# A change to a kernel

A Trainium2 kernel in raw Bass. Each change is traced through the code before it is run; then its result is given, and at the end why.

## The inputs

From the reference program:

~~~python
kernel_name = 'mk_lm_tower_d1_tok_ids512_r4_1aec15'
~~~

The reference program's inputs, by name, type and shape:

~~~text
x: int32 [8, 256]
fside_BSS_pre_trace: float32 [8, 256, 256]
fside_BSS_post_trace: float32 [8, 256, 256]
fside_BSS_attention: float32 [8, 256, 256]
L0_tok_latent_pre_weight: float32 [1, 256, 256]
L0_tok_latent_post_weight: float32 [1, 256, 256]
L0_tok_latent_pre_tau_s: float32 [1, 256, 256]
L0_tok_latent_post_tau_s: float32 [1, 256, 256]
L0_tok_v_w: float32 [128, 256]
L0_tok_v_b: float32 [128]
L0_attn_W_qkvb: float32 [1544, 128]
L0_attn_W_o: float32 [128, 512]
L0_attn_ln_g: float32 [128]
L0_attn_ln_b: float32 [128]
L0_ffn_and_w1: float32 [160, 160]
L0_ffn_and_b1: float32 [160]
L0_ffn_and_w2: float32 [160, 160]
L0_ffn_and_b2: float32 [160]
L0_ffn_or_w1: float32 [160, 160]
L0_ffn_or_b1: float32 [160]
L0_ffn_or_w2: float32 [160, 160]
L0_ffn_or_b2: float32 [160]
L0_ffn_xor_w1: float32 [160, 160]
L0_ffn_xor_b1: float32 [160]
L0_ffn_xor_w2: float32 [160, 160]
L0_ffn_xor_b2: float32 [160]
~~~

## The kernel

This version passes the check below. Parts that the changes do not touch are left out, as marked.

~~~python
from contextlib import ExitStack
import numpy as np
import concourse.bass as bass
from concourse import mybir
F32 = mybir.dt.float32
I32 = mybir.dt.int32
ALU = mybir.AluOpType
ACT = mybir.ActivationFunctionType
AX_X = mybir.AxisListType.X
P = 128
STEPS = 8
NEUR = 256
E = 128
HEADS, DH = 8, 64
NT = STEPS * NEUR // P
NPT = P // STEPS
HALVES = NEUR // P
SB = 2
CH = STEPS // SB
FEAT = 2 * 2 * DH
XW = 2 * DH + 2
QW = 4
NQ = P // 32
COMP = 2 * HEADS * STEPS + 3 * HEADS
OFF_SUM, OFF_BETA = 2 * HEADS * STEPS, 2 * HEADS * STEPS + 2 * HEADS
GE = 160
HID = 3 * GE
GIN = 8
DT = 0.001
EPS = 1e-5
ROUND = 12582912.0
C_ID, C_M16, C_M4, C_CAUS, C_RAMP, C_IOTA, C_STRI = 0, 128, 144, 148, 212, 276, 292
C_ALL = 356
PAIRS = NT // 2
ROWS_AHEAD = 4
GROUPS = NT // 4
BACK_LINKS = 24
def av(t, off, *dims, parts=P, p0=0):
    a = t[:]
    step = a.ap[0][0]
    return bass.AP(a.tensor, a.offset + p0 * step + off, [[step, parts]] + [list(d) for d in dims])
def build(nc, spk_rows, spk_cols, pre, post, att, wpre, wpost, tpre, tpost, vwT, vb, wqkvT, woT, lng, lnb,
          w1, w2, b2, consts, out):
    ctx = ExitStack()
    with ctx:
        def sb(name, shape, dt=F32):
            return ctx.enter_context(nc.sbuf_tensor(name, shape, dt))
        def sem(name):
            return ctx.enter_context(nc.semaphore(name))
        cst = sb("cst", [P, C_ALL])
        X = sb("X", [P, 2, 2 * HEADS * XW])
# ... lines 52 to 60 left out
        F = sb("F", [P, 2, 2 * HEADS * FEAT])
# ... lines 62 to 69 left out
        gam = sb("gam", [P, E])
# ... lines 71 to 74 left out
        hb_tok = sb("hb_tok", [P, NT * E])
# ... lines 76 to 78 left out
        mv = sb("mv", [P, 2, 4, 2])
        veps = sb("veps", [P, 2, 4])
        rstd = sb("rstd", [P, 2, 4])
        mhalf = sb("mhalf", [P, 4])
        xs = sb("xs", [P, 2, P])
        FT = sb("FT", [P, HEADS, 2, 2, P])
# ... lines 85 to 90 left out
        gn = sb("gn", [P, STEPS * HEADS * STEPS])
        an = sb("an", [P, STEPS * HEADS * STEPS])
        inv = sb("inv", [P, STEPS * HEADS * STEPS])
        prod = sb("prod", [P, HEADS * STEPS * STEPS])
        nn = sb("nn", [P, STEPS * HEADS * STEPS])
        den = sb("den", [P, STEPS * HEADS])
        wc = sb("wc", [P, STEPS * HEADS * STEPS])
# ... lines 98 to 101 left out
        vs = F_flat[:, 0:2048].rearrange("p (w u n) -> p w u n", w=2, u=2)
        oT = F_flat[:, 2048:4096].rearrange("p (w u c t) -> p w u c t", w=2, u=2, c=4)
        junk = F_flat[:, 4096:4096 + 12 * GE].rearrange("p (n e) -> p n e", e=GE)
        xa = sb("xa", [P, 2 * E])
        xn = sb("xn", [P, 2 * E])
        h2 = sb("h2", [P, 2, 2 * E])
        z = sb("z", [P, 2, 2 * E])
        fin = sb("fin", [P, 2, 2 * E])
        bits = sb("bits", [P, 2 * 64])
        top = sb("top", [P, 8])
        rem = sb("rem", [P, 8])
        U = sb("U", [P, 2, 2, GIN])
        UT = sb("UT", [GIN, 2, 2, P])
        w1s = sb("w1s", [GIN, 2, HID])
        w2s = sb("w2s", [P, HID])
        b2s = sb("b2s", [P, 3])
        opm = sb("opm", [P, 2, 2, 3])
        nop = sb("nop", [P, 2, 3])
        anyop = sb("anyop", [P, 2])
        act2 = sb("act2", [P, 2, 2])
        y = sb("y", [P, 12])
        res = sb("res", [P, 4])
        hot = sb("hot", [P, 64])
        comp_d = nc.dram_tensor("comp_scratch", (NT * P, COMP), F32, kind="Internal").ap()
        w_d = nc.dram_tensor("w_scratch", (NT * P, HEADS * STEPS), F32, kind="Internal").ap()
        pqk = ctx.enter_context(nc.psum_tensor("pqk", [P, 1024], F32))
        pv = ctx.enter_context(nc.psum_tensor("pv", [P, 512], F32))
        ptr = ctx.enter_context(nc.psum_tensor("ptr", [P, 2, 512], F32))
        pgr = ctx.enter_context(nc.psum_tensor("pgr", [P, 2, 512], F32))
        pms = ctx.enter_context(nc.psum_tensor("pms", [P, 512], F32))
        ident = cst[:, C_ID:C_ID + P]
        pback = [pms, pv]
        phid = [pqk[:], pgr[:].rearrange("p u n -> p (u n)")]
# ... lines 135 to 139 left out
        s_dve = sem("vector_step")
# ... lines 141 to 155 left out
        s_bvar, s_brstd = sem("back_variance"), sem("back_rstd")
        s_u, s_ut, s_uts = sem("mlp_in_ready"), sem("mlp_in_transposed"), sem("mlp_in_evacuated")
        s_hid, s_mlp = sem("hidden_ready"), sem("hidden_used")
        s_res, s_out = sem("result_ready"), [sem("result_stored0"), sem("result_stored1")]
        s_settled = sem("wait_carried")
        block = ctx.enter_context(nc.Block())
        def settled(eng):
            eng.sem_inc(s_settled, 1)
        @block.sync
        def _(sp):
            for credit_of, n in ((s_anew, 2), (s_atr, 2), (s_aev, 2), (s_hev, 2), (s_htr, 2), (s_htok, 2), (s_v, 2),
                                 (s_relu, 1), (s_vev, 1), (s_f, 32), (s_ftr, 16), (s_fev, 2), (s_comp, 2),
                                 (s_cout[0], 16), (s_cout[1], 16), (s_hb, 1), (s_xT, 1),
                                 (s_oT, 3), (s_y, 3), (s_oTs, 2), (s_wexp, 3), (s_xa, 2), (s_hid, 3), (s_ut, 2),
                                 (s_uts, 2), (s_mlp, 2), (s_out[0], 32), (s_out[1], 32)):
                sp.sem_inc(credit_of, n)
            sp.dma_start(lat[:, 2, :], tpre.rearrange("(f p) j -> p f j", p=P)).then_inc(s_tau, 16)
            sp.dma_start(lat[:, 3, :], tpost.rearrange("(f p) j -> p f j", p=P)).then_inc(s_tau, 16)
# ... lines 174 to 183 left out
            def store_blocks(t, u):
                sp.wait_ge(s_comp, t + (1 + 2))
                settled(sp)
                sp.wait_ge(s_vev, t + (1 + 1))
                settled(sp)
                sp.dma_start(comp_d[bass.ds(t * P, P), :], comp[:, u, :]).then_inc(s_cout[u], 16)
            def by_neuron(dram, hf):
                return dram[hf * (NT * P // 2):(hf + 1) * (NT * P // 2), :].rearrange("(p s) c -> p (s c)", s=STEPS)
            for hf in range(HALVES):
# ... lines 193 to 199 left out
                sp.dma_start(cc[:], by_neuron(comp_d, hf)).then_inc(s_cin, 16)
            def store_mix_weights(hf):
                sp.wait_ge(s_wc, hf + 1)
                sp.dma_start(by_neuron(w_d, hf), wc[:]).then_inc(s_wout, 16)
                sp.wait_ge(s_wout, 16 * (hf + 1))
            def load(p, w):
                sp.wait_ge(s_wexp, p * 2 + 1)
                settled(sp)
                sp.wait_ge(s_oT, p * 2 + 1)
                settled(sp)
                for u in range(2):
                    sp.dma_start(wt[:, w, u, :], w_d[bass.ds((p * 2 + u) * P, P), :]).then_inc(s_bload[w], 16)
                    sp.dma_start(vs[:, w, u, :], av(vst, (p * 2 + u) * 512, [1, 512])).then_inc(s_bload[w], 16)
            def store(p, w):
                sp.wait_ge(s_res, p + 1)
                settled(sp)
                for u in range(2):
                    sp.dma_start(out[:, bass.ds((p * 2 + u) * NPT, NPT), :].rearrange("t i e -> i t e"),
                                 fin[:, w, u * E:(u + 1) * E]).then_inc(s_out[w], 16)
            sp.wait_ge(s_f, 32 + 16 * NT)
            sp.wait_ge(s_ftr, 16 + 8 * NT)
            store_mix_weights(0)
            for p in range(3):
                load(p, p % 2)
            for p in range(PAIRS):
                if p + 3 == PAIRS // 2:
                    store_mix_weights(1)
                if p + 3 < PAIRS:
                    load(p + 3, (p + 3) % 2)
                store(p, p % 2)
            for w in range(2):
                sp.wait_ge(s_out[w], 32 + 16 * PAIRS)
        @block.gpsimd
        def _(pool):
            pool.dma_start(spk_i, spk_rows.partition_broadcast(P)).then_inc(s_spk, 16)
            pool.dma_start(col_i[:], spk_cols.rearrange("(f p) b -> p f b", p=P)).then_inc(s_spk, 16)
            pool.dma_start(cst[:], consts).then_inc(s_cst, 16)
            pool.dma_start(vw[:], vwT.rearrange("(c p) e -> p c e", p=P)).then_inc(s_w, 16)
            pool.dma_start(vbias[:], vb).then_inc(s_w, 16)
            pool.dma_start(wqkv[:], wqkvT).then_inc(s_w, 16)
            pool.dma_start(wo[:], woT.rearrange("(c p) e -> p c e", p=P)).then_inc(s_w, 16)
            pool.dma_start(gam[:], lng.partition_broadcast(P)).then_inc(s_w, 16)
            pool.dma_start(bet[:], lnb.partition_broadcast(P)).then_inc(s_w, 16)
            pool.dma_start(w1s[:], w1.rearrange("r k n -> k r n")).then_inc(s_w, 16)
            pool.dma_start(w2s[:], w2.partition_broadcast(P)).then_inc(s_w, 16)
            pool.dma_start(b2s[:], b2.partition_broadcast(P)).then_inc(s_w, 16)
            pool.wait_ge(s_lat, 1)
            with pool.Fori(0, HALVES) as hf:
# ... lines 248 to 266 left out
            with pool.Fori(0, 2) as m:
                g0 = m * 2
                for u in range(2):
                    pool.wait_ge(s_var, g0 + (u + 1))
                    nc.gpsimd.tensor_tensor(rstd[:, u, :], veps[:, u, :], mhalf[:], ALU.pow).then_inc(s_rstd, 1)
                    nc.gpsimd.tensor_tensor(av(hb_tok, (g0 + u) * 512, [E, 4], [1, E]),
                                            h_st[:, u, :].rearrange("p (t e) -> p t e", e=E),
                                            av(bet, 0, [0, 4], [1, E]), ALU.add).then_inc(s_hb, 1)
            def expand(p, w, u):
                if u == 0:
                    pool.wait_ge(s_bload[w], (p - w) * 32 + 64)
                    pool.wait_ge(s_oT, p * 2 + 1)
                nc.gpsimd.tensor_tensor(wexp[:, w, u].rearrange("p h (i t) -> p h i t", t=STEPS),
                                        av(wt, (2 * w + u) * 64, [STEPS, HEADS], [0, NPT], [1, STEPS]),
                                        av(cst, C_M16, [0, HEADS], [1, NPT], [0, STEPS]),
                                        ALU.mult).then_inc(s_wexp, 1)
            def power(p, n):
                pool.wait_ge(s_bvar, p * 2 + (n + 1))
                nc.gpsimd.tensor_tensor(rstd[:, n, 0:2], veps[:, n, 0:2], mhalf[:, 0:2], ALU.pow).then_inc(s_brstd, 1)
            for p in range(2):
                expand(p, p, 0)
# ... lines 288 to 299 left out
        def _(act):
# ... lines 301 to 315 left out
            def evacuate_h(g):
                act.wait_ge(s_hmm, g + 1)
                act.wait_ge(s_htr, g + 1)
                nc.scalar.activation(hT[:, g % 2, :], pgr[:, g % 2, :], ACT.Identity,
                                     bias=vbias[:]).then_inc(s_hev, 1)
            def keep_x(g):
                u = g % 2
                act.wait_ge(s_x, g + 1)
                nc.scalar.activation(av(x_tok, g * 512, [1, 512]), x_st[:, u, :], ACT.Copy)
                act.wait_ge(s_xtr, g + 1)
                nc.scalar.activation(av(xT, g * 512, [1, 512]), pqk[:, u * 512:(u + 1) * 512],
                                     ACT.Copy).then_inc(s_xT, 1)
# ... lines 328 to 332 left out
            def stage(t, u):
                act.wait_ge(s_v, t + 1)
                nc.scalar.activation(xs[:, u, :], av(xT, t * P, [1, P]), ACT.Copy).then_inc(s_xs, 1)
            def evacuate_qkv(t, u):
# ... lines 337 to 352 left out
                yield
            def evacuate_features(t, between=iter(())):
                for h in range(HEADS):
                    act.wait_ge(s_ftr, t * 8 + (16 + h + 1))
                    nc.scalar.activation(FT[:, h].rearrange("p r q t -> p (r q t)"), ptr[:, h % 2, :],
                                         ACT.Copy).then_inc(s_fev, 1)
                    next(between, None)
# ... lines 360 to 371 left out
            def evacuate_out(p, w):
                for u in range(2):
                    act.wait_ge(s_oT, p * 2 + (u + 1 + 3))
                    act.wait_ge(s_y, p * 2 + 1)
                    nc.scalar.activation(oT[:, w, u].rearrange("p c t -> p (c t)"), ptr[:, u, :],
                                         ACT.Copy).then_inc(s_oTs, 1)
            def evacuate_mlp_in(p, w):
                act.wait_ge(s_ut, p + (1 + 2))
                act.wait_ge(s_hid, p * 2 + 1)
                nc.scalar.activation(UT[:, w].rearrange("k u t -> k (u t)"), pback[w][0:GIN, 2 * P:4 * P],
                                     ACT.Copy).then_inc(s_uts, 1)
            evacuate_out(0, 0)
            with act.Fori(0, PAIRS // 2 - 1) as m:
# ... lines 385 to 390 left out
        @block.vector
        def _(dve):
            count = [0, 0]
            def link(ins):
                ins.then_inc(s_dve, 1)
                count[1] += 1
                dve.wait_ge(s_dve, count[0] + count[1])
            nc.vector.memset(mhalf[:], -0.5)
            nc.vector.memset(U[:], 1.0)
            dve.wait_ge(s_spk, 32)
# ... lines 401 to 405 left out
            link(nc.vector.tensor_scalar(lat[:, 0:2, :], lat[:, 0:2, :], DT, None, ALU.mult))
            nc.vector.memset(rstd[:], 0.0).then_inc(s_lat, 1)
            before = count[1]
            with dve.Fori(0, HALVES) as hf:
                for k in range(CH):
# ... lines 411 to 414 left out
                    dve.wait_ge(s_pre, c + 1)
                    def halves(out_, in0, col, in1, in0_fixed=None, op=ALU.add):
                        for b in range(SB):
                            js = slice(b * NEUR, (b + 1) * NEUR)
                            last = nc.vector.scalar_tensor_tensor(
                                out_[:, js], in0_fixed if in0_fixed is not None else in0[:, js],
                                av(col, hf * STEPS + SB * k + b, [1, 1]), in1[:, js], ALU.mult, op)
                        return last
# ... lines 423 to 434 left out
            def h_statistics(g):
                u = g % 2
                dve.wait_ge(s_htr, g + (1 + 2))
                dve.wait_ge(s_hb, max(g, 1))
                nc.vector.tensor_copy(h_st[:, u, :], ptr[:, u, :])
                for t in range(4):
# ... lines 441 to 445 left out
                link(last)
                nc.vector.tensor_scalar(veps[:, u, :], mv[:, u, :, 1], EPS, None, ALU.add).then_inc(s_var, 1)
            def h_normalise(g):
                u = g % 2
                dve.wait_ge(s_rstd, g + 1)
                dve.wait_ge(s_xT, max(g, 1))
                for t in range(4):
                    last = nc.vector.tensor_scalar(x_st[:, u, t * E:(t + 1) * E], h_st[:, u, t * E:(t + 1) * E],
                                                   mv[:, u, t, 0:1], rstd[:, u, t:t + 1], ALU.subtract, ALU.mult)
                last.then_inc(s_x, 1)
# ... lines 456 to 460 left out
            def features(t, u):
                dve.wait_ge(s_relu, t + (1 + 1))
                dve.wait_ge(s_ftr, t * 8 + 8)
                dve.wait_ge(s_cout[u], (t - u) * 8 + 16)
                for j in range(2 * HEADS):
                    base = u * 2 * HEADS * XW + j * XW
                    nc.vector.scalar_tensor_tensor(
                        F[:, u, j * FEAT:(j + 1) * FEAT].rearrange("p (r d) -> p r d", r=2),
                        av(X, base + 2, [0, 2], [1, 2 * DH]), 1.0, av(X, base, [1, 2], [1, 2 * DH]),
                        ALU.mult, ALU.mult,
                        accum_out=comp[:, u, OFF_SUM + j:OFF_SUM + j + 1]).then_inc(s_f, 1)
            def blocks(t, u):
                dve.wait_ge(s_comp, t + 2)
                dve.wait_ge(s_gram, t + 1)
                link(nc.vector.tensor_tensor(gmask[:].rearrange("p (j i t) -> p j i t", i=QW, t=STEPS),
                                             pgr[:, u, :].rearrange("p (j i t) -> p j i t", i=QW, t=STEPS),
                                             av(cst, C_M4, [0, 2 * HEADS], [1, QW], [0, STEPS]), ALU.mult))
                nc.vector.tensor_reduce(comp[:, u, 0:OFF_SUM].rearrange("p (j t) -> p j t", t=STEPS),
                                        av(gmask, 0, [32, 2 * HEADS], [1, STEPS], [STEPS, QW]), AX_X,
                                        ALU.add).then_inc(s_comp, 1)
            T3 = STEPS * HEADS
            def solve_setup(hf):
                if hf:
                    dve.wait_ge(s_wc, hf)
                nc.vector.memset(nn[:], 0.0)
                link(nc.vector.memset(inv[:], 0.0))
                nc.vector.memset(av(inv, 0, [65, STEPS], [8, HEADS]), 1.0)
                dve.wait_ge(s_cin, hf * 16 + 16)
                ccv = cc[:].rearrange("p (s c) -> p s c", c=COMP)
                nc.vector.reciprocal(rsum[:], ccv[:, :, OFF_SUM:OFF_BETA])
                link(nc.vector.tensor_scalar(beta[:], ccv[:, :, OFF_BETA:COMP], 1.0, None, ALU.add))
                rk = av(rsum, 0, [0, STEPS], [2, HEADS], [2 * HEADS, STEPS])
                gv = gn[:].rearrange("p (t h s) -> p t h s", t=STEPS, h=HEADS)
                an_v = an[:].rearrange("p (t h s) -> p t h s", t=STEPS, h=HEADS)
                nc.vector.reciprocal(beta[:], beta[:])
                nc.vector.tensor_tensor(gv, av(cc, 0, [1, STEPS], [16, HEADS], [COMP, STEPS]), rk, ALU.mult)
                link(nc.vector.tensor_tensor(an_v, av(cc, 8, [1, STEPS], [16, HEADS], [COMP, STEPS]), rk, ALU.mult))
                nc.vector.tensor_tensor(bk[:], beta[:], av(rsum, 0, [2 * HEADS, STEPS], [2, HEADS]),
                                        ALU.mult).then_inc(s_cused, 1)
                link(nc.vector.tensor_tensor(an_v, an_v, av(rsum, 1, [2 * HEADS, STEPS], [2, HEADS], [0, STEPS]),
                                             ALU.mult))
                nc.vector.tensor_tensor(gv, gv, av(bk, 0, [HEADS, STEPS], [1, HEADS], [0, STEPS]), ALU.mult)
                link(nc.vector.tensor_tensor(an_v, an_v, av(cst, C_CAUS, [STEPS, STEPS], [0, HEADS], [1, STEPS]),
                                             ALU.mult))
                link(nc.vector.tensor_tensor(gv, gv, av(cst, C_STRI, [STEPS, STEPS], [0, HEADS], [1, STEPS]),
                                             ALU.mult))
                nc.vector.memset(av(gn, 0, [65, STEPS], [8, HEADS]), -1.0)
                link(nc.vector.tensor_reduce(den[:], an[:].rearrange("p (a s) -> p a s", s=STEPS), AX_X, ALU.add))
                link(nc.vector.tensor_scalar(den[:], den[:], EPS, None, ALU.add))
                link(nc.vector.reciprocal(den[:], den[:]))
                link(nc.vector.tensor_scalar(den[:], den[:], float(DH) ** -0.5, None, ALU.mult))
            def row(dst, coef, t, n, negate):
                pr_ = av(prod, 0, [n * n, HEADS], [n, n], [1, n])
                link(nc.vector.tensor_tensor(pr_, av(inv, 0, [8, HEADS], [1, n], [T3, n]),
                                             av(coef, t * T3, [8, HEADS], [0, n], [1, n]), ALU.mult))
                link(nc.vector.tensor_reduce(av(dst, t * T3, [8, HEADS], [1, n]), pr_, AX_X, ALU.add,
                                             negate=negate))
            def solve_rows(t, n):
                row(inv, gn, t, n, True)
                row(nn, an, t, n, False)
            def solve_end(hf):
                if hf:
                    dve.wait_ge(s_wout, 16 * hf)
                link(nc.vector.tensor_tensor(nn[:].rearrange("p (a u) -> p a u", u=STEPS),
                                             nn[:].rearrange("p (a u) -> p a u", u=STEPS),
                                             av(den, 0, [1, STEPS * HEADS], [0, STEPS]), ALU.mult))
                nc.vector.tensor_tensor(wc[:].rearrange("p (u h t) -> p u h t", u=STEPS, h=HEADS),
                                        av(nn, 0, [1, STEPS], [8, HEADS], [T3, STEPS]),
                                        av(beta, 0, [HEADS, STEPS], [1, HEADS], [0, STEPS]),
                                        ALU.mult).then_inc(s_wc, 1)
            def looped(passes, links):
                assert count[1] - before == links, count[1] - before
                count[:] = [0, before + passes * links]
            HT = NT // 2
# ... lines 535 to 545 left out
            solve_setup(0)
            before = count[1]
            with dve.Fori(0, HT // 2 - 1) as m:
                count[0] = m * 10
                for u in range(2):
                    features(m * 2 + (HT + 2 + u), u)
                    blocks(m * 2 + (HT + 1 + u), 1 - u)
                    solve_rows(m * 2 + u, STEPS)
            looped(HT // 2 - 1, 10)
            blocks(NT - 1, 1)
            for t in range(STEPS - 2, STEPS):
                solve_rows(t, t + 1)
            solve_end(0)
            def w2v(t):
                return t.rearrange("p (u e) -> p u e", u=2)
            def stats(src, n):
                for u in range(2):
                    last = nc.vector.bn_stats(stat[:, u, :], src[:, u * E:(u + 1) * E])
                link(last)
                settled(dve)
                for u in range(2):
                    last = nc.vector.bn_aggr(mv[:, n, u, :], stat[:, u, :])
                link(last)
                nc.vector.tensor_scalar(veps[:, n, 0:2], mv[:, n, 0:2, 1], EPS, None, ALU.add).then_inc(s_bvar, 1)
            def normalise(src, dst, p, n):
                dve.wait_ge(s_brstd, p * 2 + (n + 1))
                for u in range(2):
                    last = nc.vector.tensor_scalar(dst[:, u * E:(u + 1) * E], src[:, u * E:(u + 1) * E],
                                                   mv[:, n, u, 0:1], rstd[:, n, u:u + 1], ALU.subtract, ALU.mult)
                link(last)
            def residual(p, w):
                dve.wait_ge(s_y, p * 2 + (2 + 3))
                nc.vector.tensor_tensor(xa[:], av(x_tok, p * 2 * E, [1, 2 * E]), pback[w][:, 0:2 * E],
                                        ALU.add).then_inc(s_xa, 1)
                dve.wait_ge(s_xa, p + (1 + 2))
                stats(xa, 0)
            def second_norm(p, w):
                normalise(xa, xn, p, 0)
                link(nc.vector.tensor_tensor(w2v(xn[:]), w2v(xn[:]), av(gam, 0, [0, 2], [1, E]), ALU.mult))
                link(nc.vector.tensor_tensor(h2[:, w], xn[:], av(hb_tok, p * 2 * E, [1, 2 * E]), ALU.add))
                stats(h2[:, w], 1)
            def mlp_inputs(p, w):
                normalise(h2[:, w], z[:, w], p, 1)
                zw = w * 2 * E
                link(nc.vector.scalar_tensor_tensor(w2v(bits[:]), av(z, zw + 16, [E, 2], [1, 64]), 0.5,
                                                    av(cst, C_RAMP, [0, 2], [1, 64]), ALU.is_gt, ALU.mult))
                link(nc.vector.tensor_reduce(top[:], bits[:].rearrange("p (n b) -> p n b", b=16), AX_X, ALU.max))
                link(nc.vector.tensor_scalar(rem[:], top[:], -1.0, 16.0, ALU.mult, ALU.add))
                dve.wait_ge(s_ut, p + 1)
                nc.vector.scalar_tensor_tensor(U[:, w, :, 0:4], top[:].rearrange("p (u n) -> p u n", u=2), 0.0,
                                               rem[:].rearrange("p (u n) -> p u n", u=2), ALU.is_gt, ALU.mult)
                nc.vector.tensor_copy(U[:, w, :, 4:7], av(z, zw + 1, [E, 2], [1, 3])).then_inc(s_u, 1)
                om = opm[:, w]
                link(nc.vector.tensor_scalar(om, av(z, zw + 1, [E, 2], [1, 3]), 0.5, None, ALU.is_gt))
                nc.vector.tensor_reduce(anyop[:], om, AX_X, ALU.max)
                link(nc.vector.tensor_scalar(nop[:], om, -1.0, 1.0, ALU.mult, ALU.add))
                nc.vector.tensor_tensor(om[:, :, 1], om[:, :, 1], nop[:, :, 0], ALU.mult)
                nc.vector.tensor_tensor(om[:, :, 2], nop[:, :, 0], nop[:, :, 1], ALU.mult)
                link(nc.vector.tensor_scalar(act2[:, w], av(z, zw, [E, 2]), 0.5, 2.0, ALU.is_ge, ALU.mult))
                link(nc.vector.tensor_tensor(act2[:, w], act2[:, w], anyop[:], ALU.mult))
            def second_layer(p, u):
                dve.wait_ge(s_hid, p * 2 + (u + 1 + 3))
                for r in range(2):
                    for op in range(3):
                        last = nc.vector.scalar_tensor_tensor(
                            junk[:, u * 6 + r * 3 + op, :], phid[u][:, r * 512 + op * GE:r * 512 + (op + 1) * GE], 0.0,
                            w2s[:, op * GE:(op + 1) * GE], ALU.max, ALU.mult,
                            accum_out=y[:, u * 6 + r * 3 + op:u * 6 + r * 3 + op + 1])
                last.then_inc(s_mlp, 1)
            def finish(p, w):
                zw = w * 2 * E
                dve.wait_ge(s_mlp, p * 2 + (2 + 2))
                link(nc.vector.tensor_tensor(y[:].rearrange("p (a o) -> p a o", o=3),
                                             y[:].rearrange("p (a o) -> p a o", o=3),
                                             av(b2s, 0, [0, 4], [1, 3]), ALU.add))
                link(nc.vector.tensor_tensor(y[:].rearrange("p (u r o) -> p u r o", r=2, o=3),
                                             y[:].rearrange("p (u r o) -> p u r o", r=2, o=3),
                                             av(opm, w * 6, [3, 2], [0, 2], [1, 3]), ALU.mult))
                link(nc.vector.tensor_reduce(res[:], y[:].rearrange("p (a o) -> p a o", o=3), AX_X, ALU.add))
                link(nc.vector.tensor_scalar(res[:], res[:], -1.0, 16.0, ALU.max, ALU.min))
                link(nc.vector.tensor_scalar(res[:], res[:], ROUND, ROUND, ALU.add, ALU.subtract))
                link(nc.vector.tensor_scalar(res[:], res[:], 0.0, 15.0, ALU.max, ALU.min))
                link(nc.vector.tensor_tensor(hot[:].rearrange("p (a k) -> p a k", k=16),
                                             av(cst, C_IOTA, [0, 4], [1, 16]), av(res, 0, [1, 4], [0, 16]),
                                             ALU.is_equal))
                link(nc.vector.tensor_tensor(w2v(hot[:]), w2v(hot[:]), av(act2, w * 2, [1, 2], [0, 32]), ALU.mult))
                zo = av(z, zw + 80, [E, 2], [1, 32])
                link(nc.vector.tensor_tensor(zo, zo, w2v(hot[:]), ALU.add))
                dve.wait_ge(s_out[w], (p - w) * 16 + 32)
                nc.vector.tensor_tensor(fin[:, w], h2[:, w], z[:, w], ALU.add).then_inc(s_res, 1)
            def back_and_finish(p, w):
                residual(p, w)
                second_layer(p - 1, 0)
                second_norm(p, w)
                second_layer(p - 1, 1)
                mlp_inputs(p, w)
                finish(p - 1, 1 - w)
            solve_setup(1)
            rows = iter(range(STEPS))
            for n in range(ROWS_AHEAD):
                t = next(rows)
                solve_rows(t, t + 1)
            residual(0, 0)
            second_norm(0, 0)
            mlp_inputs(0, 0)
            for p in range(1, 3):
                for n in range((STEPS - ROWS_AHEAD) // 2):
                    t = next(rows)
                    solve_rows(t, t + 1)
                if p == 2:
                    solve_end(1)
                back_and_finish(p, p % 2)
            before = count[1]
            with dve.Fori(0, PAIRS // 2 - 2) as m:
                count[0] = m * (2 * BACK_LINKS)
                for w in range(2):
                    back_and_finish(m * 2 + (w + 3), 1 - w)
            looped(PAIRS // 2 - 2, 2 * BACK_LINKS)
            back_and_finish(PAIRS - 1, 1)
            for u in range(2):
                second_layer(PAIRS - 1, u)
            finish(PAIRS - 1, 1)
        @block.tensor
        def _(pe):
            mm, tr = nc.tensor.matmul, nc.tensor.transpose
# ... lines 671 to 681 left out
            def h_product(g):
                pe.wait_ge(s_hev, g + 1)
                for c in range(2):
                    last = mm(pgr[:, g % 2, :], vw[:, c, :], av(attT, g * 512 + c * NEUR * STEPS, [1, 512]),
                              start=(c == 0), stop=(c == 1))
                last.then_inc(s_hmm, 1)
            def h_transpose(g):
                pe.wait_ge(s_hev, g + (1 + 2))
                pe.wait_ge(s_htok, g + 1)
                for t in range(4):
                    last = tr(ptr[:, g % 2, t * P:(t + 1) * P], hT[:, g % 2, t * P:(t + 1) * P], ident)
                last.then_inc(s_htr, 1)
            def x_transpose(g):
                u = g % 2
                pe.wait_ge(s_x, g + 1)
                pe.wait_ge(s_xT, max(g, 1))
                for t in range(4):
                    last = tr(pqk[:, u * 512 + t * P:u * 512 + (t + 1) * P], x_st[:, u, t * P:(t + 1) * P], ident)
                last.then_inc(s_xtr, 1)
# ... lines 701 to 708 left out
            def project(t, u):
# ... lines 710 to 716 left out
                mm(pv[:], xs[:, u, :], wqkv[:, 1024:1536], start=True, stop=True)
                mm(pms[:, 0:HEADS], xs[:, u, :], wqkv[:, 1536:1544], start=True, stop=True).then_inc(s_v, 1)
            def gram(t, u, h):
                pe.wait_ge(s_fev, t * 8 + (h + 1 + 2))
# ... lines 721 to 728 left out
            def transpose_head(t, u, h):
# ... lines 730 to 735 left out
                last.then_inc(s_ftr, 1)
            def front(t, u, first=False, last=False):
                transpose_head(t, u, 0)
                if not last:
                    project(t + 1, 1 - u)
                if not first:
                    gram(t - 1, 1 - u, HEADS - 1)
                for h in range(1, HEADS):
                    transpose_head(t, u, h)
                    gram(t, u, h - 1)
# ... lines 746 to 752 left out
            def mix_values(p, w):
# ... lines 754 to 761 left out
                pe.wait_ge(s_xa, p + 1)
                pe.wait_ge(s_uts, p + 1)
                for u in range(2):
                    pe.wait_ge(s_oTs, p * 2 + (u + 1 + 2))
# ... lines 766 to 769 left out
            def first_layer(p, w):
                pe.wait_ge(s_u, p + 1)
                for u in range(2):
                    last = mm(pback[w][0:GIN, (2 + u) * P:(3 + u) * P], U[:, w, u, :], ident, start=True, stop=True)
                last.then_inc(s_ut, 1)
                pe.wait_ge(s_uts, p + (1 + 2))
                for u in range(2):
                    pe.wait_ge(s_mlp, p * 2 + (u + 1))
                    for r in range(2):
                        last = mm(phid[u][:, r * 512:r * 512 + HID], UT[:, w, u, :], w1s[:, r, :], start=True, stop=True)
                    last.then_inc(s_hid, 1)
            mix_values(0, 0)
            with pe.Fori(0, PAIRS // 2 - 1) as m:
# ... lines 783 to 788 left out
def constants():
# ... lines 790 to 797 left out
    c[:, C_RAMP:C_RAMP + 64] = np.tile(16 - np.arange(16), 4)
    c[:, C_IOTA:C_IOTA + 16] = np.arange(16)
    return c
def kernel(**inputs):
# ... lines 802 to 827 left out
    args = [nc.dram_tensor(k, v.shape, mybir.dt.from_np(v.dtype), kind="ExternalInput").ap()
            for k, v in arrays.items()]
    out = nc.dram_tensor("out", (STEPS, NEUR, E), F32, kind="ExternalOutput").ap()
# ... lines 831 to 833 left out
~~~

## The check

Each version is built for the chip and then run in the instruction-level simulator with its race detector on. The run must end, and the outputs must be finite and agree with the reference within bounds. A version can fail by a data race, a semaphore race, a deadlock, NaN or inf, wrong values, a read of memory that it has not written, or a refusal by the build. The simulator fills memory that was never written with NaN and refuses most reads of bytes that still belong to an earlier tile.

## Change 1, to the kernel above

~~~diff
--- before.py
+++ after.py
@@ -34,7 +34,7 @@
 PAIRS = NT // 2
 ROWS_AHEAD = 4
 GROUPS = NT // 4
-BACK_LINKS = 24
+TWO_PAIRS = 31
 def av(t, off, *dims, parts=P, p0=0):
     a = t[:]
     step = a.ap[0][0]
@@ -91,7 +91,7 @@
         gn = sb("gn", [P, STEPS * HEADS * STEPS])
         an = sb("an", [P, STEPS * HEADS * STEPS])
         inv = sb("inv", [P, STEPS * HEADS * STEPS])
-        prod = sb("prod", [P, HEADS * STEPS * STEPS])
+        prod = sb("prod", [P, 2, HEADS * STEPS * STEPS])
         nn = sb("nn", [P, STEPS * HEADS * STEPS])
         den = sb("den", [P, STEPS * HEADS])
         wc = sb("wc", [P, STEPS * HEADS * STEPS])
@@ -102,11 +102,11 @@
         vs = F_flat[:, 0:2048].rearrange("p (w u n) -> p w u n", w=2, u=2)
         oT = F_flat[:, 2048:4096].rearrange("p (w u c t) -> p w u c t", w=2, u=2, c=4)
         junk = F_flat[:, 4096:4096 + 12 * GE].rearrange("p (n e) -> p n e", e=GE)
+        FT_flat = FT[:].rearrange("p h r q t -> p (h r q t)")
+        z_all = FT_flat[:, 0:NT * E]
+        h2_all = FT_flat[:, NT * E:2 * NT * E]
         xa = sb("xa", [P, 2 * E])
         xn = sb("xn", [P, 2 * E])
-        h2 = sb("h2", [P, 2, 2 * E])
-        z = sb("z", [P, 2, 2 * E])
-        fin = sb("fin", [P, 2, 2 * E])
         bits = sb("bits", [P, 2 * 64])
         top = sb("top", [P, 8])
         rem = sb("rem", [P, 8])
@@ -115,13 +115,13 @@
         w1s = sb("w1s", [GIN, 2, HID])
         w2s = sb("w2s", [P, HID])
         b2s = sb("b2s", [P, 3])
-        opm = sb("opm", [P, 2, 2, 3])
-        nop = sb("nop", [P, 2, 3])
-        anyop = sb("anyop", [P, 2])
-        act2 = sb("act2", [P, 2, 2])
-        y = sb("y", [P, 12])
-        res = sb("res", [P, 4])
-        hot = sb("hot", [P, 64])
+        opm = sb("opm", [P, 4, 3])
+        nop = sb("nop", [P, 4, 3])
+        anyop = sb("anyop", [P, 4])
+        act2 = sb("act2", [P, 4])
+        y = sb("y", [P, 4, 2, 3])
+        res = sb("res", [P, 8])
+        hot = sb("hot", [P, 8 * 16])
         comp_d = nc.dram_tensor("comp_scratch", (NT * P, COMP), F32, kind="Internal").ap()
         w_d = nc.dram_tensor("w_scratch", (NT * P, HEADS * STEPS), F32, kind="Internal").ap()
         pqk = ctx.enter_context(nc.psum_tensor("pqk", [P, 1024], F32))
@@ -156,7 +156,7 @@
         s_bvar, s_brstd = sem("back_variance"), sem("back_rstd")
         s_u, s_ut, s_uts = sem("mlp_in_ready"), sem("mlp_in_transposed"), sem("mlp_in_evacuated")
         s_hid, s_mlp = sem("hidden_ready"), sem("hidden_used")
-        s_res, s_out = sem("result_ready"), [sem("result_stored0"), sem("result_stored1")]
+        s_res, s_out = sem("result_ready"), sem("result_stored")
         s_settled = sem("wait_carried")
         block = ctx.enter_context(nc.Block())
         def settled(eng):
@@ -167,7 +167,7 @@
                                  (s_relu, 1), (s_vev, 1), (s_f, 32), (s_ftr, 16), (s_fev, 2), (s_comp, 2),
                                  (s_cout[0], 16), (s_cout[1], 16), (s_hb, 1), (s_xT, 1),
                                  (s_oT, 3), (s_y, 3), (s_oTs, 2), (s_wexp, 3), (s_xa, 2), (s_hid, 3), (s_ut, 2),
-                                 (s_uts, 2), (s_mlp, 2), (s_out[0], 32), (s_out[1], 32)):
+                                 (s_uts, 2), (s_mlp, 2)):
                 sp.sem_inc(credit_of, n)
             sp.dma_start(lat[:, 2, :], tpre.rearrange("(f p) j -> p f j", p=P)).then_inc(s_tau, 16)
             sp.dma_start(lat[:, 3, :], tpost.rearrange("(f p) j -> p f j", p=P)).then_inc(s_tau, 16)
@@ -210,25 +210,23 @@
                 for u in range(2):
                     sp.dma_start(wt[:, w, u, :], w_d[bass.ds((p * 2 + u) * P, P), :]).then_inc(s_bload[w], 16)
                     sp.dma_start(vs[:, w, u, :], av(vst, (p * 2 + u) * 512, [1, 512])).then_inc(s_bload[w], 16)
-            def store(p, w):
-                sp.wait_ge(s_res, p + 1)
-                settled(sp)
-                for u in range(2):
-                    sp.dma_start(out[:, bass.ds((p * 2 + u) * NPT, NPT), :].rearrange("t i e -> i t e"),
-                                 fin[:, w, u * E:(u + 1) * E]).then_inc(s_out[w], 16)
+            def store(b):
+                sp.wait_ge(s_res, b + 1)
+                for t in range(4 * b, 4 * b + 4):
+                    sp.dma_start(out[:, t * NPT:(t + 1) * NPT, :].rearrange("t i e -> i t e"),
+                                 z_all[:, t * E:(t + 1) * E]).then_inc(s_out, 16)
             sp.wait_ge(s_f, 32 + 16 * NT)
             sp.wait_ge(s_ftr, 16 + 8 * NT)
             store_mix_weights(0)
-            for p in range(3):
+            for p in range(PAIRS):
+                if p == PAIRS // 2:
+                    store_mix_weights(1)
                 load(p, p % 2)
-            for p in range(PAIRS):
-                if p + 3 == PAIRS // 2:
-                    store_mix_weights(1)
-                if p + 3 < PAIRS:
-                    load(p + 3, (p + 3) % 2)
-                store(p, p % 2)
-            for w in range(2):
-                sp.wait_ge(s_out[w], 32 + 16 * PAIRS)
+                if p % 2 and p > 4:
+                    store((p - 5) // 2)
+            for b in range((PAIRS - 4) // 2, PAIRS // 2):
+                store(b)
+            sp.wait_ge(s_out, 16 * NT)
         @block.gpsimd
         def _(pool):
             pool.dma_start(spk_i, spk_rows.partition_broadcast(P)).then_inc(s_spk, 16)
@@ -391,10 +389,14 @@
         @block.vector
         def _(dve):
             count = [0, 0]
-            def link(ins):
+            def step(ins):
                 ins.then_inc(s_dve, 1)
                 count[1] += 1
-                dve.wait_ge(s_dve, count[0] + count[1])
+                return count[0] + count[1]
+            def link(ins, meanwhile=iter(())):
+                done = step(ins)
+                next(meanwhile, None)
+                dve.wait_ge(s_dve, done)
             nc.vector.memset(mhalf[:], -0.5)
             nc.vector.memset(U[:], 1.0)
             dve.wait_ge(s_spk, 32)
@@ -509,18 +511,26 @@
                 link(nc.vector.tensor_scalar(den[:], den[:], EPS, None, ALU.add))
                 link(nc.vector.reciprocal(den[:], den[:]))
                 link(nc.vector.tensor_scalar(den[:], den[:], float(DH) ** -0.5, None, ALU.mult))
-            def row(dst, coef, t, n, negate):
-                pr_ = av(prod, 0, [n * n, HEADS], [n, n], [1, n])
-                link(nc.vector.tensor_tensor(pr_, av(inv, 0, [8, HEADS], [1, n], [T3, n]),
-                                             av(coef, t * T3, [8, HEADS], [0, n], [1, n]), ALU.mult))
-                link(nc.vector.tensor_reduce(av(dst, t * T3, [8, HEADS], [1, n]), pr_, AX_X, ALU.add,
-                                             negate=negate))
+            def products(b, coef, t, n):
+                return nc.vector.tensor_tensor(av(prod, b * 512, [n * n, HEADS], [n, n], [1, n]),
+                                               av(inv, 0, [8, HEADS], [1, n], [T3, n]),
+                                               av(coef, t * T3, [8, HEADS], [0, n], [1, n]), ALU.mult)
+            def row(dst, b, t, n, negate):
+                return nc.vector.tensor_reduce(av(dst, t * T3, [8, HEADS], [1, n]),
+                                               av(prod, b * 512, [n * n, HEADS], [n, n], [1, n]), AX_X, ALU.add,
+                                               negate=negate)
             def solve_rows(t, n):
-                row(inv, gn, t, n, True)
-                row(nn, an, t, n, False)
+                inv_prod = step(products(0, gn, t, n))
+                mix_prod = step(products(1, an, t - 1, n))
+                dve.wait_ge(s_dve, inv_prod)
+                step(row(inv, 0, t, n, True))
+                dve.wait_ge(s_dve, mix_prod)
+                link(row(nn, 1, t - 1, n, False))
             def solve_end(hf):
                 if hf:
                     dve.wait_ge(s_wout, 16 * hf)
+                link(products(1, an, STEPS - 1, STEPS))
+                link(row(nn, 1, STEPS - 1, STEPS, False))
                 link(nc.vector.tensor_tensor(nn[:].rearrange("p (a u) -> p a u", u=STEPS),
                                              nn[:].rearrange("p (a u) -> p a u", u=STEPS),
                                              av(den, 0, [1, STEPS * HEADS], [0, STEPS]), ALU.mult))
@@ -550,121 +560,130 @@
                 for u in range(2):
                     features(m * 2 + (HT + 2 + u), u)
                     blocks(m * 2 + (HT + 1 + u), 1 - u)
-                    solve_rows(m * 2 + u, STEPS)
+                    solve_rows(m * 2 + (u + 1), STEPS)
             looped(HT // 2 - 1, 10)
             blocks(NT - 1, 1)
-            for t in range(STEPS - 2, STEPS):
-                solve_rows(t, t + 1)
+            solve_rows(STEPS - 1, STEPS)
             solve_end(0)
             def w2v(t):
                 return t.rearrange("p (u e) -> p u e", u=2)
-            def stats(src, n):
+            def stats(src, n, meanwhile=iter(())):
                 for u in range(2):
                     last = nc.vector.bn_stats(stat[:, u, :], src[:, u * E:(u + 1) * E])
-                link(last)
+                link(last, meanwhile)
                 settled(dve)
                 for u in range(2):
                     last = nc.vector.bn_aggr(mv[:, n, u, :], stat[:, u, :])
                 link(last)
                 nc.vector.tensor_scalar(veps[:, n, 0:2], mv[:, n, 0:2, 1], EPS, None, ALU.add).then_inc(s_bvar, 1)
-            def normalise(src, dst, p, n):
-                dve.wait_ge(s_brstd, p * 2 + (n + 1))
-                for u in range(2):
-                    last = nc.vector.tensor_scalar(dst[:, u * E:(u + 1) * E], src[:, u * E:(u + 1) * E],
-                                                   mv[:, n, u, 0:1], rstd[:, n, u:u + 1], ALU.subtract, ALU.mult)
-                link(last)
-            def residual(p, w):
+            def second_layer(p):
+                dve.wait_ge(s_mlp, p * 2 + 2)
+                for u in range(2):
+                    dve.wait_ge(s_hid, p * 2 + (u + 1 + 3))
+                    for r in range(2):
+                        for op in range(3):
+                            last = nc.vector.scalar_tensor_tensor(
+                                junk[:, u * 6 + r * 3 + op, :], phid[u][:, r * 512 + op * GE:r * 512 + (op + 1) * GE],
+                                0.0, w2s[:, op * GE:(op + 1) * GE], ALU.max, ALU.mult,
+                                accum_out=y[:, y_pair[0] * 2 + u, r, op:op + 1])
+                            if r * 3 + op == 5:
+                                last.then_inc(s_mlp, 1)
+                            yield
+            def some(steps, n):
+                for _ in range(n):
+                    next(steps, None)
+            def two_norms(p, w, mlp):
                 dve.wait_ge(s_y, p * 2 + (2 + 3))
                 nc.vector.tensor_tensor(xa[:], av(x_tok, p * 2 * E, [1, 2 * E]), pback[w][:, 0:2 * E],
                                         ALU.add).then_inc(s_xa, 1)
                 dve.wait_ge(s_xa, p + (1 + 2))
                 stats(xa, 0)
-            def second_norm(p, w):
-                normalise(xa, xn, p, 0)
-                link(nc.vector.tensor_tensor(w2v(xn[:]), w2v(xn[:]), av(gam, 0, [0, 2], [1, E]), ALU.mult))
-                link(nc.vector.tensor_tensor(h2[:, w], xn[:], av(hb_tok, p * 2 * E, [1, 2 * E]), ALU.add))
-                stats(h2[:, w], 1)
-            def mlp_inputs(p, w):
-                normalise(h2[:, w], z[:, w], p, 1)
-                zw = w * 2 * E
-                link(nc.vector.scalar_tensor_tensor(w2v(bits[:]), av(z, zw + 16, [E, 2], [1, 64]), 0.5,
-                                                    av(cst, C_RAMP, [0, 2], [1, 64]), ALU.is_gt, ALU.mult))
-                link(nc.vector.tensor_reduce(top[:], bits[:].rearrange("p (n b) -> p n b", b=16), AX_X, ALU.max))
-                link(nc.vector.tensor_scalar(rem[:], top[:], -1.0, 16.0, ALU.mult, ALU.add))
+                for u in range(2):
+                    last = nc.vector.scalar_tensor_tensor(xn[:, u * E:(u + 1) * E], xa[:, u * E:(u + 1) * E],
+                                                          mv[:, 0, u, 0:1], gam[:], ALU.subtract, ALU.mult)
+                scaled = step(last)
+                some(mlp, 3)
+                dve.wait_ge(s_dve, scaled)
+                dve.wait_ge(s_brstd, p * 2 + 1)
+                for u in range(2):
+                    last = nc.vector.scalar_tensor_tensor(av(h2_all, p * 2 * E + u * E, [1, E]),
+                                                          xn[:, u * E:(u + 1) * E], rstd[:, 0, u:u + 1],
+                                                          av(hb_tok, p * 2 * E + u * E, [1, E]), ALU.mult, ALU.add)
+                link(last, mlp)
+                settled(dve)
+                stats(av(h2_all, p * 2 * E, [1, 2 * E]), 1, mlp)
+                some(mlp, 4)
+                dve.wait_ge(s_brstd, p * 2 + 2)
+                for u in range(2):
+                    last = nc.vector.tensor_scalar(av(z_all, p * 2 * E + u * E, [1, E]),
+                                                   av(h2_all, p * 2 * E + u * E, [1, E]), mv[:, 1, u, 0:1],
+                                                   rstd[:, 1, u:u + 1], ALU.subtract, ALU.mult)
+                link(last, mlp)
+                link(nc.vector.scalar_tensor_tensor(w2v(bits[:]), av(z_all, p * 2 * E + 16, [E, 2], [1, 64]), 0.5,
+                                                    av(cst, C_RAMP, [0, 2], [1, 64]), ALU.is_gt, ALU.mult), mlp)
+                link(nc.vector.tensor_reduce(top[:], bits[:].rearrange("p (n b) -> p n b", b=16), AX_X, ALU.max), mlp)
+                rest = step(nc.vector.tensor_scalar(rem[:], top[:], -1.0, 16.0, ALU.mult, ALU.add))
                 dve.wait_ge(s_ut, p + 1)
+                nc.vector.tensor_copy(U[:, w, :, 4:7], av(z_all, p * 2 * E + 1, [E, 2], [1, 3]))
+                dve.wait_ge(s_dve, rest)
                 nc.vector.scalar_tensor_tensor(U[:, w, :, 0:4], top[:].rearrange("p (u n) -> p u n", u=2), 0.0,
-                                               rem[:].rearrange("p (u n) -> p u n", u=2), ALU.is_gt, ALU.mult)
-                nc.vector.tensor_copy(U[:, w, :, 4:7], av(z, zw + 1, [E, 2], [1, 3])).then_inc(s_u, 1)
-                om = opm[:, w]
-                link(nc.vector.tensor_scalar(om, av(z, zw + 1, [E, 2], [1, 3]), 0.5, None, ALU.is_gt))
-                nc.vector.tensor_reduce(anyop[:], om, AX_X, ALU.max)
-                link(nc.vector.tensor_scalar(nop[:], om, -1.0, 1.0, ALU.mult, ALU.add))
-                nc.vector.tensor_tensor(om[:, :, 1], om[:, :, 1], nop[:, :, 0], ALU.mult)
-                nc.vector.tensor_tensor(om[:, :, 2], nop[:, :, 0], nop[:, :, 1], ALU.mult)
-                link(nc.vector.tensor_scalar(act2[:, w], av(z, zw, [E, 2]), 0.5, 2.0, ALU.is_ge, ALU.mult))
-                link(nc.vector.tensor_tensor(act2[:, w], act2[:, w], anyop[:], ALU.mult))
-            def second_layer(p, u):
-                dve.wait_ge(s_hid, p * 2 + (u + 1 + 3))
-                for r in range(2):
-                    for op in range(3):
-                        last = nc.vector.scalar_tensor_tensor(
-                            junk[:, u * 6 + r * 3 + op, :], phid[u][:, r * 512 + op * GE:r * 512 + (op + 1) * GE], 0.0,
-                            w2s[:, op * GE:(op + 1) * GE], ALU.max, ALU.mult,
-                            accum_out=y[:, u * 6 + r * 3 + op:u * 6 + r * 3 + op + 1])
-                last.then_inc(s_mlp, 1)
-            def finish(p, w):
-                zw = w * 2 * E
-                dve.wait_ge(s_mlp, p * 2 + (2 + 2))
-                link(nc.vector.tensor_tensor(y[:].rearrange("p (a o) -> p a o", o=3),
-                                             y[:].rearrange("p (a o) -> p a o", o=3),
-                                             av(b2s, 0, [0, 4], [1, 3]), ALU.add))
-                link(nc.vector.tensor_tensor(y[:].rearrange("p (u r o) -> p u r o", r=2, o=3),
-                                             y[:].rearrange("p (u r o) -> p u r o", r=2, o=3),
-                                             av(opm, w * 6, [3, 2], [0, 2], [1, 3]), ALU.mult))
-                link(nc.vector.tensor_reduce(res[:], y[:].rearrange("p (a o) -> p a o", o=3), AX_X, ALU.add))
+                                               rem[:].rearrange("p (u n) -> p u n", u=2), ALU.is_gt,
+                                               ALU.mult).then_inc(s_u, 1)
+                for _ in mlp:
+                    pass
+            def finish(b):
+                zb = b * 4 * E
+                link(nc.vector.tensor_scalar(opm[:], av(z_all, zb + 1, [E, 4], [1, 3]), 0.5, None, ALU.is_gt))
+                nc.vector.tensor_reduce(anyop[:], opm[:], AX_X, ALU.max)
+                nc.vector.tensor_scalar(act2[:], av(z_all, zb, [E, 4]), 0.5, 2.0, ALU.is_ge, ALU.mult)
+                link(nc.vector.tensor_scalar(nop[:], opm[:], -1.0, 1.0, ALU.mult, ALU.add))
+                dve.wait_ge(s_mlp, b * 4 + (4 + 2))
+                nc.vector.tensor_tensor(y[:].rearrange("p v r o -> p (v r) o"), y[:].rearrange("p v r o -> p (v r) o"),
+                                        av(b2s, 0, [0, 8], [1, 3]), ALU.add)
+                nc.vector.tensor_tensor(opm[:, :, 1], opm[:, :, 1], nop[:, :, 0], ALU.mult)
+                nc.vector.tensor_tensor(opm[:, :, 2], nop[:, :, 0], nop[:, :, 1], ALU.mult)
+                link(nc.vector.tensor_tensor(act2[:], act2[:], anyop[:], ALU.mult))
+                link(nc.vector.tensor_tensor(y[:], y[:], av(opm, 0, [3, 4], [0, 2], [1, 3]), ALU.mult))
+                link(nc.vector.tensor_reduce(res[:], y[:].rearrange("p v r o -> p (v r) o"), AX_X, ALU.add))
                 link(nc.vector.tensor_scalar(res[:], res[:], -1.0, 16.0, ALU.max, ALU.min))
                 link(nc.vector.tensor_scalar(res[:], res[:], ROUND, ROUND, ALU.add, ALU.subtract))
                 link(nc.vector.tensor_scalar(res[:], res[:], 0.0, 15.0, ALU.max, ALU.min))
                 link(nc.vector.tensor_tensor(hot[:].rearrange("p (a k) -> p a k", k=16),
-                                             av(cst, C_IOTA, [0, 4], [1, 16]), av(res, 0, [1, 4], [0, 16]),
+                                             av(cst, C_IOTA, [0, 8], [1, 16]), av(res, 0, [1, 8], [0, 16]),
                                              ALU.is_equal))
-                link(nc.vector.tensor_tensor(w2v(hot[:]), w2v(hot[:]), av(act2, w * 2, [1, 2], [0, 32]), ALU.mult))
-                zo = av(z, zw + 80, [E, 2], [1, 32])
-                link(nc.vector.tensor_tensor(zo, zo, w2v(hot[:]), ALU.add))
-                dve.wait_ge(s_out[w], (p - w) * 16 + 32)
-                nc.vector.tensor_tensor(fin[:, w], h2[:, w], z[:, w], ALU.add).then_inc(s_res, 1)
-            def back_and_finish(p, w):
-                residual(p, w)
-                second_layer(p - 1, 0)
-                second_norm(p, w)
-                second_layer(p - 1, 1)
-                mlp_inputs(p, w)
-                finish(p - 1, 1 - w)
+                hv = hot[:].rearrange("p (v k) -> p v k", k=32)
+                link(nc.vector.tensor_tensor(hv, hv, av(act2, 0, [1, 4], [0, 32]), ALU.mult))
+                zo = av(z_all, zb + 80, [E, 4], [1, 32])
+                link(nc.vector.tensor_tensor(zo, zo, hv, ALU.add))
+                nc.vector.tensor_tensor(av(z_all, zb, [1, 4 * E]), av(h2_all, zb, [1, 4 * E]),
+                                        av(z_all, zb, [1, 4 * E]), ALU.add).then_inc(s_res, 1)
+            y_pair = [0]
+            def back(p, w):
+                y_pair[0] = 1 - w
+                two_norms(p, w, second_layer(p - 1))
             solve_setup(1)
-            rows = iter(range(STEPS))
-            for n in range(ROWS_AHEAD):
-                t = next(rows)
+            for t in range(1, ROWS_AHEAD):
                 solve_rows(t, t + 1)
-            residual(0, 0)
-            second_norm(0, 0)
-            mlp_inputs(0, 0)
-            for p in range(1, 3):
-                for n in range((STEPS - ROWS_AHEAD) // 2):
-                    t = next(rows)
-                    solve_rows(t, t + 1)
-                if p == 2:
-                    solve_end(1)
-                back_and_finish(p, p % 2)
+            two_norms(0, 0, iter(()))
+            for t in range(ROWS_AHEAD, STEPS):
+                solve_rows(t, t + 1)
+                if t == (STEPS + ROWS_AHEAD) // 2:
+                    back(1, 1)
+            solve_end(1)
+            back(2, 0)
+            finish(0)
             before = count[1]
             with dve.Fori(0, PAIRS // 2 - 2) as m:
-                count[0] = m * (2 * BACK_LINKS)
-                for w in range(2):
-                    back_and_finish(m * 2 + (w + 3), 1 - w)
-            looped(PAIRS // 2 - 2, 2 * BACK_LINKS)
-            back_and_finish(PAIRS - 1, 1)
-            for u in range(2):
-                second_layer(PAIRS - 1, u)
-            finish(PAIRS - 1, 1)
+                count[0] = m * TWO_PAIRS
+                back(m * 2 + 3, 1)
+                back(m * 2 + 4, 0)
+                finish(m + 1)
+            looped(PAIRS // 2 - 2, TWO_PAIRS)
+            back(PAIRS - 1, 1)
+            y_pair[0] = 1
+            for _ in second_layer(PAIRS - 1):
+                pass
+            finish(PAIRS // 2 - 1)
         @block.tensor
         def _(pe):
             mm, tr = nc.tensor.matmul, nc.tensor.transpose
~~~

### Trace

1. Hunks in order.
   - `BACK_LINKS = 24` becomes `TWO_PAIRS = 31`.
   - `prod` doubles to `[P, 2, 512]`.
   - `z_all` and `h2_all` become views of `FT`; `h2`, `z` and `fin` go.
   - `nop`, `anyop`, `y`, `res`, `hot` grow to four tiles; `opm` and `act2` are only reshaped.
   - `s_out` becomes one semaphore and its credits go.
   - SP: `store(b)` writes four tiles, and loads and stores are reordered.
   - DVE: `step` is added and `link` gains `meanwhile`.
   - `solve_rows` and `solve_end` shift the `nn` row by one.
   - `second_layer` becomes a generator, `two_norms` fuses the norms, and `finish` works on two pairs.
   - The driver loop changes.

2. Space and views. `FT` holds 8*2*2*128 = 4096 words per partition. NT = 16 and E = 128, so `z_all` is words 0..2047 and `h2_all` words 2048..4095, which fits exactly. `prod` adds 2 KiB and the three removed buffers free 6 KiB, far more than the small arrays add.

3. Is `FT` still in use when `two_norms(0, 0, ...)` first writes `h2_all`? ACT writes `FT` in `evacuate_features`, and PE reads it in `gram`. Earlier in its stream DVE runs `blocks(NT - 1, 1)`, which has `dve.wait_ge(s_gram, t + 1)`, that is 16, and then reads all of `pgr[:, 1, :]`. The increment site is left out, but this wait guards the finished gram of tile 15, and `gram` in turn waits for `s_fev`. The printed waits therefore form a chain ACT to PE to DVE ahead of the new writes.

4. Link counts. New `solve_rows` makes step, step, step, link = 4 counts. Two of them plus two links in `blocks` give 10, matching `looped(HT // 2 - 1, 10)`. `two_norms` counts 2 (stats), 1 (`scaled`), 1 (h2), 2 (stats), 1 (z), 1 (bits), 1 (top), 1 (`rest`) = 10. `finish` has opm, nop, act2, y, res, clamp, round, clamp, hot, hv, zo = 11. Thus 2*10 + 11 = 31, so the assert holds.

5. Solve arithmetic. Row 0 of `inv` is already the unit row, so starting at t = 1 loses nothing. The first loop has m = 0..2, t = 1..6, and t = 7 follows. `nn` rows are t-1 = 0..6, and `solve_end` makes row 7. For row t-1, the extra source rows meet zeros of `an`; the old looped form already needed those zeros when it used n = 8 before later `inv` rows were solved. Row t-1 of `inv` was finished by the preceding call's final `link`. At hf = 1, t = 1..3, then 4, 5, 6, `back(1, 1)`, 7: every row is covered once.

6. Does `row(inv, 0, t, n, True)` collide with the second product? That product reads `inv` rows 0..n-1, row t included. The row write waits for `inv_prod` only, so it can be issued before `mix_prod` is counted. This is a write after a read on one engine. The Trainium skill gives VectorE a strict FIFO queue and says that the next op starts only when the pipe is empty; its stale-data warning concerns reading after writing. The earlier product therefore consumes its inputs before the reduce stores. Even the value is harmless, because `an[t-1][t]` is zero. How the detector counts such a pair is not stated. The read-after-write edges are covered: `inv_prod` for buffer 0, `mix_prod` for buffer 1, and the last `link` before the next call.

7. Fused norm. `xn = (xa - mean) * gam`, then `xn * rstd + hb`, equals the old expression. `mv[:, 0]` is linked inside `stats`; `scaled` and `s_brstd >= 2p+1` precede the h2 operation. `link(last, mlp)` precedes `bn_stats` of h2, and `s_brstd >= 2p+2` precedes z. The `bits`, `top`, `rem` chain is waited through `rest`, and `s_u` rides the last U write.

8. Generator order. Yields consumed in `two_norms` are 3 + 1 + 1 + 4 + 1 + 1 + 1 = 12, and `for _ in mlp` drains any remainder. At entry `s_mlp >= 2p+2` means every earlier layer is complete (credit 2), which replaces the old per-pair wait that protected `junk`. PE for hid of pair p-1 needs `s_u` of p-1 and `s_mlp` from p-2, all issued before `back(p)`, so no cycle appears in the printed part.

9. `y` slots. `back(1)` puts pair 0 in slots 0,1; `back(2)` puts pair 1 in slots 2,3; `finish(0)` waits for `s_mlp >= 6` = 2 + 4. The loop m = 0 handles pairs 2,3 and `finish(1)` at 10; m = 1 handles 4,5 and `finish(2)` at 14. The tail puts pair 6 in 0,1 and pair 7 in 2,3, with `finish(3)` at 18 = 2 + 16. The lazy read of `y_pair[0]` happens inside the same `back`, so the index is right.

10. `finish` hazards. The `nop` link follows the `anyop` reduce before `opm` is changed. The act2 link follows the y add and both `opm` writes before the product. Shapes agree: `[P, 4, 2, 3]` against `[3, 4], [0, 2], [1, 3]`; `hot` is 8*16 = 4*32. Tile 4b+v uses slot v throughout. The zo link precedes the final in-place add, which carries `s_res`.

11. SP order. Load(2) needs `s_wexp >= 5` and `s_oT >= 5`, that is pair 0 expanded and at least two oT counts. `store_mix_weights(1)` precedes load(4) and needs `solve_end(1)`, after only `back(1)`, which uses first-half loads. Store(0) follows load(5); `finish(0)` needs pairs up to 2. Store(1) follows load(7); `finish(1)` needs pairs up to 4. Stores 2 and 3 come last. Nothing before those finishes needs a later load, so no deadlock.

12. Removed waits. The `s_out[w]` wait guarded reuse of `fin`; each result now has its own words of `z_all`, never rewritten after `s_res`. The 16 stores make 256 = `16 * NT`, waited for only in full. The removed `settled(sp)` leaves a static wait directly before a DMA, the form already used in `store_mix_weights`.

13. Weighing. Parts of `gram`, `mix_values`, `project`, `transpose_head` and `constants` are left out and decide nothing by themselves here. The riskiest new access is the overlap in step 6, ordered only by VectorE's in-order execution; the `FT` reuse is closed by `dve.wait_ge(s_gram, t + 1)`. The forecast is a pass, with a data race on `inv` as the remaining doubt.

Verdict before the run: it passes the check (chance of passing: 69 in 100).

### Result

The version failed with a data race.

~~~text
RaceCondition: Single-core race (core 0)
WRITE(inv) without proper synchronization with prior op READ(inv) which is DVE instruction #352, but this WRITE is only synchronized with DVE instructions through #351.
Prior Instruction I-1414 : DVE TensorTensor out=[dt.float32@prod_set+512:[[1024, 128], [1, 512]]] in=[dt.float32@inv_set:[[512, 128], [1, 64], [64, 8]], dt.float32@an_set:R[DVE_tmp_1419][[512, 128], [8, 8], [0, 8], [1, 8]]] op=AluOpType.mult  update:S[vector_step]++1
Current Instruction I-1424 : DVE TensorReduce out=[dt.float32@inv_set:R[DVE_tmp_1425][[512, 128], [1, 64]]] in=[dt.float32@prod_set:[[1024, 128], [8, 64], [1, 8]]] op=AluOpType.add axis=AxisListType.X negate=True  update:S[vector_step]++1
~~~

## Why change 1 failed

Another version passed the same check. Against the failing version:

~~~diff
--- before.py
+++ after.py
@@ -520,11 +520,9 @@
                                                av(prod, b * 512, [n * n, HEADS], [n, n], [1, n]), AX_X, ALU.add,
                                                negate=negate)
             def solve_rows(t, n):
-                inv_prod = step(products(0, gn, t, n))
-                mix_prod = step(products(1, an, t - 1, n))
-                dve.wait_ge(s_dve, inv_prod)
-                step(row(inv, 0, t, n, True))
-                dve.wait_ge(s_dve, mix_prod)
+                products(0, gn, t, n)
+                link(products(1, an, t - 1, n))
+                row(inv, 0, t, n, True)
                 link(row(nn, 1, t - 1, n, False))
             def solve_end(hf):
                 if hf:
@@ -556,12 +554,12 @@
             solve_setup(0)
             before = count[1]
             with dve.Fori(0, HT // 2 - 1) as m:
-                count[0] = m * 10
+                count[0] = m * 6
                 for u in range(2):
                     features(m * 2 + (HT + 2 + u), u)
                     blocks(m * 2 + (HT + 1 + u), 1 - u)
                     solve_rows(m * 2 + (u + 1), STEPS)
-            looped(HT // 2 - 1, 10)
+            looped(HT // 2 - 1, 6)
             blocks(NT - 1, 1)
             solve_rows(STEPS - 1, STEPS)
             solve_end(0)
~~~

`solve_rows` issues both products and then runs `dve.wait_ge(s_dve, inv_prod)`, which counts only the first one. `row(inv, 0, t, n, True)` then writes row t of `inv`. The second product reads `inv` rows 0..n-1 through `[T3, n]`, and row t lies in that range, because n is 8 in the loop and t + 1 elsewhere.

The message fits. The read is #352, with `prod` at offset 512, and the write is synchronized only through #351. `mix_prod` is waited for one line too late. The rule behind the message is that a later DVE write needs a wait or an explicit drain that covers the earlier DVE read of the same bytes; queue order does not count.

The earlier kernel's `link` after every product supplied that wait. The repair puts `link` on the second product, ahead of `row(inv, ...)`, so the wait covers both reads. That is a real ordering, not a silenced check.

A chip is likely unharmed. The overlapped row t is multiplied by `an[t-1][t]`, which the causal mask makes zero: the looped old form, reading all 8 rows before later ones were solved, already needed those zeros. The Trainium skill gives VectorE a strict FIFO queue; its measured stale-data cases are reads after writes, so it does not settle this write after a read. Not run on a chip.

The trace in hindsight. Step 6 found the exact pair and let it go: "The earlier product therefore consumes its inputs before the reduce stores." That turned queue order into an ordering the check would accept, although the same step admitted that the detector's treatment of such a pair was unstated. It also cited the skill's pipe-empty rule without a later remark of the same paragraph, that a next op which is not held starts earlier.

The printed code pointed the other way. The old `row` linked each product before its reduce, and `finish` still puts a linked `nop` between the `anyop` reduce that reads `opm` and the writes to `opm`. Against that, `inv_prod` is one count short of the second product.

The zero factor in step 6 bears on values only and cannot close a race. Step 13 kept this pair as a doubt but ranked it below a pass. The recounts in steps 4, 8 and 9 hold: 10, 31, 12 yields, and the `s_mlp` values 6, 10, 14 and 18.

To carry over. When one wait per instruction is split into numbered waits, check for every write that the count waited for covers all earlier readers of those bytes on the same VectorE queue, not only the producer of its own input.
